# A change to a kernel

A Trainium2 kernel in raw Bass. Each change is traced through the code before it is run; then its result is given, and at the end why.

## The inputs

The reference program's inputs, by name, type and shape:

~~~text
L0_attn_hidden_states: float32 [1, 1024, 256]
L0_attn_ln1_w: float32 [256]
L0_attn_W_in: float32 [256, 770]
L0_attn_conv_w: float32 [4, 512]
L0_attn_conv_b: float32 [512]
L0_attn_dt_bias: float32 [2]
L0_attn_A_log: float32 [2]
L0_attn_D: float32 [2]
L0_attn_norm_w: float32 [256]
L0_attn_W_out: float32 [256, 256]
L0_attn_ln2_w: float32 [256]
L0_attn_w1: float32 [256, 1024]
L0_attn_w3: float32 [256, 1024]
L0_attn_w2: float32 [1024, 256]
L0_ffn_factors: float32 [8, 256, 256]
L0_ffn_bias: float32 [256]
L1_attn_W_Q: float32 [32, 256, 64]
L1_attn_W_K: float32 [8, 256, 64]
L1_attn_W_V: float32 [8, 256, 64]
L1_attn_W_O: float32 [8, 64, 256]
L1_ffn_gate_w: float32 [8, 256]
L1_ffn_w1: float32 [8, 704, 256]
L1_ffn_w3: float32 [8, 704, 256]
L1_ffn_w2: float32 [8, 256, 704]
~~~

## The kernel

This version passes the check below. Parts that the changes do not touch are left out, as marked.

~~~python
from contextlib import ExitStack
import numpy as np
import concourse.bass as bass
from concourse import mybir
F32 = mybir.dt.float32
F32R = mybir.dt.float32r
BF16 = mybir.dt.bfloat16
I32 = mybir.dt.int32
U32 = mybir.dt.uint32
ALU = mybir.AluOpType
ACT = mybir.ActivationFunctionType
AX_X = mybir.AxisListType.X
P = 128
T = 1024
TT = T // P
D = 256
KD = D // P
GT = 4
GROUPS = TT // GT
GW = GT * P
# ... lines 21 to 28 left out
HEADS = 8
DH = 64
QH = 32 // HEADS
QKV = HEADS * DH
QB = QKV // P
E = 8
I = 704
IH = I // 2
IB = (I + P - 1) // P
ILAST = I - (IB - 1) * P
# ... lines 39 to 45 left out
C_IDENT, C_LE, C_GT, C_LT, C_ONES, C_NEGS, C_NEGA, C_IOTA = 0, 128, 256, 384, 512, 640, 768, 896
C_TOKEN = C_IOTA + 24
N_CONST = C_TOKEN + TT + 1
def build(nc, x_in, small_in, const_in, w_in, w_out, f_w13, f_w2, factors, ffn_bias, wq, wk, wv, wo,
          gate, m_w1, m_w3, m_w2, m_w2t, out):
    slots_in = nc.dram_tensor("expert_in", [SLOT_TILES * P, SLOT_W], F32, kind="Internal").ap()
    with ExitStack() as ctx:
        def sb(name, cols, dt=F32):
            return ctx.enter_context(nc.sbuf_tensor(name, [P, cols], dt))
        def sem(name):
            return ctx.enter_context(nc.semaphore(name))
        def view(tensor, start, *dims):
            n = int(np.prod(dims))
            a = tensor[:, start:start + n]
            if len(dims) == 2:
                return a.rearrange("p (a b) -> p a b", a=dims[0])
            if len(dims) == 3:
                return a.rearrange("p (a b c) -> p a b c", a=dims[0], b=dims[1])
            return a
        def overlay(name, below, cols):
            with ExitStack() as scope:
                if below:
                    scope.enter_context(nc.sbuf_tensor(name + "_below", [P, below], F32))
# ... lines 69 to 74 stand in the diff
                 for name, below in (("qkv_w_hi", WQ_AT + KD * QKV), ("qkv_w_lo", FAC_AT + KD * D))]
        hT_lo = view(overlay("hT_lo", WQ_AT + QH * KD * QKV + KD * T, KD * T), 0, KD, T)
        A_AT = WQ_AT + QH * KD * QKV + 2 * KD * T
        ffn_a = [view(overlay(name, A_AT + i * FB * GW, FB * GW), 0, FB, GW) for i, name in enumerate(("ffn_a_hi", "ffn_a_lo"))]
        early = sb("early", 2 * E * KD * I)
        k_lo = view(overlay("k_lo", QB * T, QB * T), 0, QB, T)
        fw13_split = [view(overlay(name, below, 2 * KD * FF), 0, 2 * KD, FF)
                      for name, below in (("ffn_w_hi", E * IB * D - 2 * KD * FF), ("ffn_w_lo", 0))]
        fw2_split = [view(overlay(name, below, FB * D), 0, FB, D)
                     for name, below in (("ffn_w2_hi", 2 * KD * FF + FB * D), ("ffn_w2_lo", 2 * KD * FF))]
        mid = sb("mid", E * IB * D)
        at = 0
        win_sb = view(early, at, KD, N_IN); at += FAC_AT
        fac_sb = view(early, at, RANK, KD * D); at += RANK * KD * D
        wq_sb = view(early, at, QH, KD * QKV); at += QH * KD * QKV
        zs = view(early, at, KD, T); kv_at = at; at += KD * T
        yg = view(early, at, KD, T); at += KD * T
        xpad = view(early, at, CONV_BLOCKS, T + TAPS - 1)
        at += CONV_BLOCKS * (T + TAPS - 1)
        cv = view(early, at, CONV_BLOCKS, T)
        at += CONV_BLOCKS * T
        assert at <= 2 * E * KD * I
# ... lines 97 to 102 stand in the diff
        fw13 = mid[:, at:at + 2 * KD * FF].rearrange("p (w k n) -> p w k n", w=2, k=KD); at += 2 * KD * FF
        fw2 = view(mid, at, FB, D); at += FB * D
        wout_sb = view(mid, at, KD, D); at += KD * D
        tok = view(mid, at, 2, 2 * P); at += 4 * P
        ddx = view(mid, at, 2, H_SSD * P); at += 4 * P
        ramp = view(mid, at, 2, H_SSD * P); at += 4 * P
        decays = view(mid, at, 2, 4 * P); at += 8 * P
        mt = view(mid, at, 2, H_SSD * P); at += 4 * P
        ce = view(mid, at, 2, H_SSD * P); at += 4 * P
        sq = view(mid, at, 2, H_SSD * P); at += 4 * P
        state = view(mid, at, 2, H_SSD, P); at += 2 * H_SSD * P
        assert at <= E * IB * D
        qT = view(mid, 0, QB, T)
        v_sb = view(mid, 2 * QB * T, TT, QKV)
        ew2 = view(mid, 0, E, IB * D)
        q_hi, q_lo = (view(overlay(name, 5120 + i * QB * P, QB * P), 0, QB, P) for i, name in enumerate(("q_hi", "q_lo")))
        work = sb("work", 7 * 1024)
        wo_sb = view(work, 6144, QB, D)
# ... lines 121 to 123 left out
        eg = view(work, at, 2, IH); at += I
        ea = view(work, at, 2, I); at += 2 * I
# ... lines 126 to 129 left out
        ident, le_m, gt_m, lt_m, ones = (cst[:, c:c + P] for c in (C_IDENT, C_LE, C_GT, C_LT, C_ONES))
# ... lines 131 to 149 left out
        nmax = sb("nmax", TT * HEADS)
        psums = sb("psums", TT * HEADS)
        pinv = sb("pinv", TT * HEADS)
# ... lines 153 to 157 left out
        base_e = view(dts_t, 0, TT + 1, E)
# ... lines 159 to 174 left out
        with nc.sbuf_tensor("rows", [P, 2 * TT * D + KD * T + TT * SLOT_W], F32) as rows_t:
# ... lines 176 to 181 left out
        zT = view(hT_t, 1024, QB, P)
        routed_T = view(hT_t, 1536, 2, KD * P)
        probs = [work[:, b * 1024:(b + 1) * 1024] for b in range(3)] + [hT_t[:, 0:1024]]
        pT = [work[:, 3072:4096], work[:, 4096:5120], xn_t[:, 0:1024], xn_t[:, 1024:2048]]
        split_t = sb("split", 4 * KD * I, F32R)
        split_w = [[view(split_t, (w * 2 + part) * KD * I, KD, I) for part in range(2)] for w in range(2)]
        xsT_t = sb("xsT", 4 * D, F32R)
        xsT = [[view(xsT_t, (2 * part + b) * D, KD, P) for b in range(2)] for part in range(2)]
        ps = ctx.enter_context(nc.psum_tensor("ps", [P, 8, 512], F32))
# ... lines 191 to 196 left out
        s_e13, s_e2 = sem("expert_w13_loaded"), sem("expert_w2_loaded")
# ... lines 198 to 200 left out
        s_var, s_rstd, s_hh, s_tr, s_hT = (sem(n) for n in (
            "variance", "rstd", "normalised", "transposed", "feature_major"))
# ... lines 203 to 210 left out
            "y_sum", "state_sum", "state", "y_gated", "y_squared", "square_sum"))
        s_yv, s_yr = sem("y_variance"), sem("y_rstd")
        s_wn = sem("wout_scaled")
        s_mo, s_r2 = sem("mixer_out"), sem("mixer_residual")
        s_xr = sem("x_plus_residual")
        s_gu, s_sg, s_fa, s_fo, s_x1 = (sem(n) for n in (
            "ffn_gate_up", "ffn_silu", "ffn_act", "ffn_out", "x1"))
        s_fsum, s_wqsum = sem("factors_summed"), sem("wq_summed")
        s_xb, s_mx, s_x2 = sem("x_plus_bias"), sem("mixing"), sem("x2")
        s_qkv, s_qa, s_qd = sem("qkv"), sem("qkv_scalar"), sem("qkv_vector")
# ... lines 221 to 227 stand in the diff
        s_slots, s_scat, s_table, s_dest = sem("slots"), sem("scattered"), sem("tile_table"), sem("destinations")
        s_now, s_idle = sem("slot_tails_ready"), sem("pool_waited")
        s_xs = [sem(f"slot_tile_loaded{b}") for b in range(2)]
        s_ext, s_exT, s_eg, s_eu, s_esg, s_ea = (sem(n) for n in (
            "slot_tile_transposed", "slot_tile_T", "expert_gate", "expert_up", "expert_silu", "expert_act"))
        s_eat, s_eaa, s_ead, s_ey, s_eyc = (sem(n) for n in (
            "act_transposed", "act_T_scalar", "act_T_vector", "expert_y", "expert_y_copied"))
        s_eys = sem("expert_y_scattered")
        s_xhi, s_eid = sem("slot_tile_hi"), sem("tile_experts")
        s_hTlo, s_fwhi, s_fwlo = sem("feature_major_lo"), sem("ffn_w_hi"), sem("ffn_w_lo")
# ... lines 238 to 250 left out
        def vector_fills(q):
            return sum(is_k(i) or i % 2 == 1 for i in range(q + 1))
        def qv_dst(q):
            g, j = divmod(q, 12)
            if j < 4:
                return qT[:, j, g * GW:(g + 1) * GW], float(DH) ** -0.5
            return v_sb[:, g * GT + j - 8, :], 1.0
        PAIRS = HEADS // 2
        STEPS = TT * PAIRS
        def k_parts(q):
# ... lines 261 to 266 stand in the diff
        def score_row(u):
            at = score_banks(u)
            return ps[:, at:at + 2, :].rearrange("p a b -> p (a b)")[:, 0:(u // HEADS + 1) * P]
        block = ctx.enter_context(nc.Block())
        PH_MIX, PH_FFN, PH_FAC, PH_ATT, PH_MOE = range(5)
        NORMS = [(PH_MIX, 0), (PH_MIX, 1), (PH_FFN, 0), (PH_FFN, 1), (PH_FAC, 0), (PH_ATT, 0), (PH_FAC, 1), (PH_ATT, 1)]
        def norms_to(ph, g):
            return NORMS.index((ph, g)) + 1
        def mixer_bank(t):
            return ps[:, 3 + t // 2, (t % 2) * D:(t % 2 + 1) * D]
        def mixing_bank(t):
            at = (t % 2) * D
            return ps[:, 2 + t // 2 if t < GT else (t - GT) // 2, at:at + D]
# ... lines 280 to 283 left out
        def _(sp):
            xv = x_in.rearrange("(t p) d -> p t d", p=P)
            for g in range(GROUPS):
                sp.dma_start(x[:, g * GT:(g + 1) * GT, :], xv[:, g * GT:(g + 1) * GT, :]).then_inc(s_x[g], 16)
# ... lines 288 to 294 left out
            sp.dma_start(gate_sb, gate).then_inc(s_gate, 16)
            sp.wait_ge(s_pad, 1)
            for e in range(E):
                sp.dma_start(slots_in[e * T:(e + 1) * T, :].rearrange("(t p) w -> p t w", p=P),
                             pad[:, :].unsqueeze(1).broadcast_to([P, TT, SLOT_W])).then_inc(s_padded, 16)
            sp.dma_start(slots_in[E * T:, :], pad[:, :]).then_inc(s_padded, 16)
            sp.wait_ge(s_r2, TT)
            for dst, w in zip(qkv_src[1:], (wk, wv)):
                sp.dma_start(dst, w.rearrange("p k n -> p (k n)")).then_inc(s_kv, 16)
            sp.wait_ge(s_x1, TT)
# ... lines 305 to 311 stand in the diff
                sp.dma_start(ew3[:, e], m_w3[:, e]).then_inc(s_e13, 16)
            sp.dma_start(out[T:, :], pad[:, 0:D]).then_inc(s_out, 16)
# ... lines 314 to 320 stand in the diff
            sp.wait_ge(s_sc, TT * HEADS)
# ... lines 322 to 327 stand in the diff
            sp.dma_start(mid[0:ILAST, :].rearrange("p (e r) -> p e r", e=E)[:, :, (IB - 1) * D:],
                         m_w2t).then_inc(s_e2, 16)
            sp.wait_ge(s_x3, TT)
            sp.dma_start(out[(TT - 1) * P:T, :], x[:, TT - 1, :]).then_inc(s_out, 16)
            def load_slots(i, b):
                tile = nc.sync.value_load(region[0:1, bass.ds(i, 1)], min_val=0, max_val=SLOT_TILES - 1)
                sp.dma_start(xs[:, b], slots_in[bass.ts(tile, P), :]).then_inc(s_xs[b], 16)
            sp.wait_ge(s_table, 1)
            sp.wait_ge(s_scat, TOP * TT * 16)
            for b in range(2):
# ... lines 338 to 348 left out
        def _(pool):
            n_pool = [0]
            def link(ins):
                n_pool[0] += 1
                ins.then_inc(s_pool, 1)
                pool.wait_ge(s_pool, n_pool[0])
# ... lines 355 to 362 left out
            def along(a):
                return a.unsqueeze(2).broadcast_to([P, H_SSD, P])
            def rstds(ph, g):
                pool.wait_ge(s_var, norms_to(ph, g))
                c = slice(g * GT, (g + 1) * GT)
# ... lines 368 to 377 left out
            for r in range(1, RANK):
                link(nc.gpsimd.tensor_tensor(fac_sb[:, 0], fac_sb[:, 0], fac_sb[:, r], ALU.add))
            nc.gpsimd.tensor_scalar(fac_sb[:, 0], fac_sb[:, 0], float(1.0 / np.sqrt(RANK)), None,
                                    ALU.mult).then_inc(s_fsum, 1)
            for c in range(TT):
# ... lines 383 to 387 left out
                nc.gpsimd.tensor_tensor(by_head(ramp[:, b]), le_m.unsqueeze(1).broadcast_to([P, H_SSD, P]),
# ... lines 389 to 395 left out
                if c < TT - 1:
                    nc.gpsimd.tensor_tensor(by_head(ddx[:, b]), tok[:, b, 0:P].unsqueeze(1).broadcast_to([P, H_SSD, P]),
# ... lines 398 to 408 left out
            for t in range(TT):
                pool.wait_ge(s_r2, t + 1)
                nc.gpsimd.tensor_tensor(x[:, t, :], x[:, t, :], xn[:, t, :], ALU.add).then_inc(s_xr, 1)
            pool.wait_ge(s_wq, 16)
            for r in range(1, QH):
                ins = nc.gpsimd.tensor_tensor(wq_sb[:, 0], wq_sb[:, 0], wq_sb[:, r], ALU.add)
# ... lines 415 to 418 left out
            for g in range(GROUPS):
                rstds(PH_FAC, g)
                for t in range(g * GT, (g + 1) * GT):
                    pool.wait_ge(s_hh, GT * (norms_to(PH_FAC, g) - 1) + t % GT + 1)
                    nc.gpsimd.tensor_tensor(x[:, t, :], x[:, t, :], bias_sb[:, :], ALU.add).then_inc(s_xb, 1)
                rstds(PH_ATT, g)
            def split_queries(m):
                i, pair = divmod(m, PAIRS)
                if m >= PAIRS:
                    pool.wait_ge(s_sc, 2 * (m - PAIRS) + 2)
                q = qT[:, pair, i * P:(i + 1) * P]
                nc.gpsimd.tensor_copy(q_hi[:, pair, :], q).then_inc(s_qhi, 1)
                pool.wait_ge(s_qhi, m + 1)
                nc.gpsimd.tensor_tensor(q_lo[:, pair, :], q, q_hi[:, pair, :].bitcast(F32),
# ... lines 433 to 435 left out
            pool.wait_ge(s_qa, scalar_fills(QB - 1))
            pool.wait_ge(s_qd, vector_fills(QB - 1))
            for m in range(HEADS // 2):
                split_queries(m)
            for i in range(TT + 2):
                if i + 1 < TT:
                    for pair in range(2):
                        split_queries((i + 1) * HEADS // 2 + pair)
                if i >= 2:
                    t = i - 2
                    pool.wait_ge(s_slots, t + 1)
# ... lines 447 to 456 left out
                if i + 1 < TT:
                    if i >= 2:
                        pool.wait_ge(s_scat, (i - 1) * TOP * 16)
                    for pair in range(2, 4):
                        split_queries((i + 1) * HEADS // 2 + pair)
            def return_rows(i, b, first=False):
# ... lines 463 to 467 left out
                nc.gpsimd.indirect_dma_start(
                    out=out, out_offset=bass.IndirectOffsetOnAxis(ap=dest_now[:, b:b + 1], axis=0),
                    in_=ey[:, b], in_offset=None, compute_op=ALU.add).then_inc(s_eys, 16)
# ... lines 471 to 478 left out
        def _(act):
            n_act = [0]
            def link(ins):
                n_act[0] += 1
                ins.then_inc(s_act, 1)
                act.wait_ge(s_act, n_act[0])
            def feature_major(ph, g, scale_col=None):
                act.wait_ge(s_tr, norms_to(ph, g))
                for k in range(KD):
                    dst = (hT_hi if ph in (PH_FFN, PH_ATT) else hT)[:, k, g * GW:(g + 1) * GW]
                    if scale_col is None:
                        last = nc.scalar.copy(dst, ps[:, k, :])
# ... lines 491 to 498 left out
            nc.scalar.activation(psums[:, 0:1], mhalf[:, 0:1], ACT.Copy)
# ... lines 500 to 502 left out
            def projected(q):
# ... lines 504 to 508 left out
                else:
                    c = fb - 2
                    nc.scalar.copy(xpad[:, c, TAPS - 1 + g * GW:TAPS - 1 + (g + 1) * GW], bank)
# ... lines 512 to 541 left out
            def chunk(c):
# ... lines 543 to 546 left out
                nc.scalar.copy(tok[:, b], ps[:, 0, 0:2 * P]).then_inc(s_tok, 1)
# ... lines 548 to 558 left out
            for f in range(FB):
                c = slice(f * P, (f + 1) * P)
                nc.scalar.copy(fw13_split[0][:, :, c], w13[:, :, c]).then_inc(s_fwhi, 1)
            act.wait_ge(s_mo, TT)
            nc.scalar.copy(fw2_split[0], fw2).then_inc(s_f2hi, 1)
            feature_major(PH_FFN, 0, C_LN2)
            def act_hi(q):
                act.wait_ge(s_fa, q + 1)
                nc.scalar.copy(ffn_a[0][:, q % FB, :], ffn_act[q % 2]).then_inc(s_ahi, 1)
            for q in range(GROUPS * FB):
                if FB + 2 <= q < FB + 5:
# ... lines 570 to 573 left out
                    nc.scalar.copy(qkv_w[0][:, q - FB - 2, :], qkv_src[q - FB - 2]).then_inc(s_pwhi, 1)
# ... lines 575 to 586 left out
            for q in range(FILLS):
# ... lines 588 to 591 left out
                if is_k(q):
                    act.wait_ge(s_qkv, q + 1)
                    nc.scalar.copy(k_parts(q)[0], ps[:, 2 + q % 6, :]).then_inc(s_qa, 1)
                elif q % 2 == 0:
                    act.wait_ge(s_qkv, q + 1)
                    dst, scale = qv_dst(q)
                    nc.scalar.activation(dst, ps[:, 2 + q % 6, :], ACT.Copy, scale=scale).then_inc(s_qa, 1)
            def attend(u):
                i, n = divmod(u, HEADS)
                w = (i + 1) * P
                act.wait_ge(s_max, u + 1)
                if u >= 4:
                    act.wait_ge(s_pt, u - 3)
# ... lines 605 to 621 stand in the diff
                    act.wait_ge(s_lg, i - 1)
                nc.scalar.copy(routed_T[:, i % 2], ps[:, 6 + i % 2, 0:D]).then_inc(s_rTc, 1)
            def logits_exp(i):
# ... lines 625 to 645 stand in the diff
                nc.scalar.activation(eg, ps[:, 0:2, 0:IH], ACT.Silu).then_inc(s_esg, 1)
            def expert_aT(i, b):
                act.wait_ge(s_eat, i + 1)
                nc.scalar.copy(eaT[:, b, 0:4, :].rearrange("p a b -> p (a b)"), ps[:, 4, :]).then_inc(s_eaa, 1)
            def expert_y(i, b, first=False):
                act.wait_ge(s_ey, i + 1)
                act.wait_ge(s_now, i + 1)
                if not first:
                    act.wait_ge(s_eys, 16 * (i - 1))
                nc.scalar.activation(ey[:, b], ps[:, 6, 0:D], ACT.Copy, scale=w_now[:, b:b + 1]).then_inc(s_eyc, 1)
            def weights_hi(e, w):
                nc.scalar.copy(split_w[w][0].rearrange("p k n -> p (k n)").unsqueeze(1),
                               (ew1, ew3)[w][:, bass.ds(e, 1), :]).then_inc(s_whi[w], 1)
            def expert_of(i):
                return nc.scalar.value_load(eid[0:1, bass.ds(i, 1)], min_val=0, max_val=E - 1)
            def slot_tile_hi(i, b):
                act.wait_ge(s_ext, i + 1)
                nc.scalar.copy(xsT[0][b], ps[:, 7, 0:D].rearrange("p (k t) -> p k t", k=KD)).then_inc(s_xhi, 1)
            def next_weights(i, first=False):
# ... lines 665 to 672 left out
                nc.scalar.copy(idle_act[:, 0:1], mhalf[:, 0:1])
                weights_hi(e, 1)
            act.wait_ge(s_eid, 1)
            act.wait_ge(s_e13, 2 * E * 16)
            act.wait_ge(s_out, (TT + 1) * 16)
            act.wait_ge(s_lg, TT)
            nc.scalar.copy(idle_act[:, 1:2], mhalf[:, 0:1])
# ... lines 680 to 702 left out
        def _(dve):
            n_dve = [0]
            def link(ins):
                n_dve[0] += 1
                ins.then_inc(s_dve, 1)
                dve.wait_ge(s_dve, n_dve[0])
            V = nc.vector
            def variances(ph, src, g, given=0):
                for t in range(g * GT + given, (g + 1) * GT):
                    if ph == PH_FFN:
                        dve.wait_ge(s_r2, t + 1)
                    elif ph == PH_FAC:
                        dve.wait_ge(s_x1, t + 1)
                    elif ph == PH_ATT:
# ... lines 717 to 719 left out
                for t in range(g * GT, (g + 1) * GT):
                    ins = V.bn_aggr(mv[:, t, :], stats[:, t, :])
                link(ins)
                c = slice(g * GT, (g + 1) * GT)
                if ph == PH_FFN:
                    link(V.tensor_tensor(veps2[:, c], mv[:, c, 0], mv[:, c, 0], ALU.mult))
                    V.scalar_tensor_tensor(veps[:, c], mv[:, c, 1], EPS, veps2[:, c], ALU.add,
                                           ALU.add).then_inc(s_var, 1)
                else:
                    V.tensor_scalar(veps[:, c], mv[:, c, 1], EPS, None, ALU.add).then_inc(s_var, 1)
            def normalise(ph, src, g):
                dve.wait_ge(s_rstd, norms_to(ph, g))
                for t in range(g * GT, (g + 1) * GT):
# ... lines 733 to 743 left out
            for g in range(GROUPS):
                c = slice(g * GT, (g + 1) * GT)
# ... lines 746 to 748 left out
                V.tensor_scalar(veps2[:, c], veps2[:, c], EPS, None, ALU.add).then_inc(s_var2, 1)
                dve.wait_ge(s_rstd2, g + 1)
                link(V.tensor_tensor(rstd2[:, c], rstd2[:, c], rstd[:, c], ALU.mult))
                for t in range(g * GT, (g + 1) * GT):
# ... lines 753 to 758 left out
            V.tensor_copy(ident_b[:, :], ident)
# ... lines 760 to 767 left out
            def row(c):
                return small[:, c:c + H_SSD].unsqueeze(1).broadcast_to([P, TT, H_SSD])
            dve.wait_ge(s_dtp, 1)
            link(V.tensor_tensor(dts[6], ps[:, 6, 64:64 + TT * H_SSD].rearrange("p (t h) -> p t h", h=H_SSD),
                                 row(C_DTB), ALU.add))
            V.scalar_tensor_tensor(dts_t[:, 48:64], dts_t[:, 96:112], -1.0, dts_t[:, 96:112], ALU.mult,
                                   ALU.min).then_inc(s_dtv, 1)
            def convolve(g):
                dve.wait_ge(s_evac, (g + 1) * CONV_BLOCKS)
                for k in range(TAPS - 1):
                    for c in range(CONV_BLOCKS):
# ... lines 779 to 781 left out
                        V.scalar_tensor_tensor(a, xpad[:, c, k + g * GW:k + (g + 1) * GW],
                                               small[:, C_CONVW + 4 * c + k:C_CONVW + 4 * c + k + 1], a,
                                               ALU.mult, ALU.add).then_inc(s_conv, 1)
            convolve(0)
            dve.wait_ge(s_dta, 1)
            V.tensor_scalar(dts[4], dts[3], 1.0, None, ALU.add).then_inc(s_dtv, 1)
            dve.wait_ge(s_dtv, 2)
            link(V.tensor_scalar(dts[7], dts[4], -1.0, None, ALU.add))
            link(V.tensor_scalar(dts[8], dts[7], 0.0, None, ALU.is_equal))
            link(V.tensor_tensor(dts[7], dts[7], dts[8], ALU.add))
            link(V.reciprocal(dts[9], dts[7]))
            dve.wait_ge(s_dta, 3)
            link(V.tensor_tensor(dts[9], dts[9], dts[5], ALU.mult))
            link(V.tensor_tensor(dts[9], dts[9], dts[8], ALU.add))
            link(V.tensor_tensor(dts[9], dts[9], dts[3], ALU.mult))
            V.scalar_tensor_tensor(dts_t[:, 0:16], dts_t[:, 96:112], 0.0, dts_t[:, 144:160], ALU.max,
                                   ALU.add).then_inc(s_dtv, 1)
            dve.wait_ge(s_dtv, 3)
            link(V.tensor_scalar(ea_log[:, :], ea_log[:, :], -1.0, None, ALU.mult))
            V.tensor_tensor(dts[1], dts[0], ea_log[:, :].unsqueeze(1).broadcast_to([P, TT, H_SSD]),
# ... lines 802 to 817 left out
            for c in range(TT):
                b = c % 2
                if c < TT - 1:
                    masked(c + 1)
                    dve.wait_ge(s_st, c + 1)
                    for h in range(H_SSD):
                        if c == 0:
                            last = V.tensor_copy(state[:, 1, h], ps[:, 5, h * P:(h + 1) * P])
                        else:
                            dve.wait_ge(s_state, c)
                            last = V.scalar_tensor_tensor(state[:, 1 - b, h], state[:, b, h], dec[:, 1, c, h:h + 1],
                                                          ps[:, 5, h * P:(h + 1) * P], ALU.mult, ALU.add)
                    last.then_inc(s_state, 1)
                dve.wait_ge(s_y, c + 1)
                for h in range(H_SSD):
                    ins = V.scalar_tensor_tensor(
                        yg[:, h, c * P:(c + 1) * P], cv[:, 0, c * P:(c + 1) * P], small[:, C_D + h:C_D + h + 1],
                        ps[:, 3 + b, h * P:(h + 1) * P], ALU.mult, ALU.add)
# ... lines 836 to 839 left out
            V.tensor_scalar(veps2[:, :], ps[:, 7, 0:TT], 1.0 / D, EPS, ALU.mult, ALU.add).then_inc(s_yv, 1)
            dve.wait_ge(s_yr, 1)
            def mixer_residual(t):
                dve.wait_ge(s_mo, t - t % 2 + 2)
                V.scalar_tensor_tensor(xn[:, t, :], mixer_bank(t), rstd2[:, t:t + 1], xn[:, t, :],
                                       ALU.mult, ALU.add).then_inc(s_r2, 1)
            def feature_major_lo(ph, g):
                dve.wait_ge(s_hT, norms_to(ph, g))
                c = slice(g * GW, (g + 1) * GW)
# ... lines 849 to 856 left out
            def ffn_w_lo(f):
                dve.wait_ge(s_fwhi, f + 1)
                c = slice(f * P, (f + 1) * P)
# ... lines 860 to 885 left out
            def ffn_residual(tiles):
                for t in tiles:
                    dve.wait_ge(s_fo, t + 1)
                    dve.wait_ge(s_xr, t + 1)
                    V.tensor_tensor(x[:, t, :], x[:, t, :], ps[:, 6 + t % 2, 0:D], ALU.add).then_inc(s_x1, 1)
            def mixing_residual(tiles):
                for t in tiles:
                    dve.wait_ge(s_mx, t - t % 2 + 2)
                    dve.wait_ge(s_xb, t + 1)
                    V.tensor_tensor(x[:, t, :], x[:, t, :], mixing_bank(t), ALU.add).then_inc(s_x2, 1)
            for t in range(GT):
# ... lines 897 to 900 left out
            variances(PH_FFN, xn, 0, given=GT - 1)
            for t in range(GT, TT):
# ... lines 903 to 911 left out
            ffn_residual(range(GT))
# ... lines 913 to 915 left out
            ffn_residual(range(GT, TT - 2))
            mixing_residual(range(GT))
# ... lines 918 to 924 left out
            for q in range(FILLS):
                if q == 4:
                    mixing_residual(range(GT, TT))
# ... lines 928 to 931 left out
                    feature_major_lo(PH_ATT, 1)
                if is_k(q):
                    dve.wait_ge(s_qa, scalar_fills(q))
                    hi, lo = k_parts(q)
                    V.tensor_tensor(lo, ps[:, 2 + q % 6, :], hi.bitcast(F32), ALU.subtract).then_inc(s_qd, 1)
                elif q % 2:
                    dve.wait_ge(s_qkv, q + 1)
                    dst, scale = qv_dst(q)
                    V.tensor_scalar(dst, ps[:, 2 + q % 6, :], scale, None, ALU.mult).then_inc(s_qd, 1)
# ... lines 941 to 953 stand in the diff
            iota_e = iota[:, 0:E].unsqueeze(1).broadcast_to([P, TOP, E])
            def route_variance(t):
                dve.wait_ge(s_x3, t + 1)
                link(V.bn_stats(stats[:, t, :], x[:, t, :]))
                link(V.bn_aggr(mv[:, t, :], stats[:, t, :]))
                V.tensor_scalar(veps[:, t:t + 1], mv[:, t, 1:2], EPS, None, ALU.add).then_inc(s_var, 1)
            def route_normalise(t):
                dve.wait_ge(s_rstd, GROUPS * PH_MOE + t + 1)
                V.tensor_scalar(hh[:, t, :], x[:, t, :], mv[:, t, 0:1], rstd[:, t:t + 1],
                                ALU.subtract, ALU.mult).then_inc(s_hh, 1)
            def route_max(t):
                dve.wait_ge(s_lg, t + 1)
                V.tensor_reduce(rs[0][:, t:t + 1], ps[:, 6 + t % 2, D:D + E], AX_X, ALU.max,
                                negate=True).then_inc(s_lmax, 1)
            def route_choice(t):
                dve.wait_ge(s_lexp, t + 1)
                link(V.reciprocal(rs[2][:, t:t + 1], rs[1][:, t:t + 1]))
                link(V.tensor_scalar(prob_e[:, t, :], prob_e[:, t, :], rs[2][:, t:t + 1], None, ALU.mult))
                link(V.max(top_v[:, t, :], prob_e[:, t, :]))
                link(V.max_index(top_i[:, t, :], top_v[:, t, :], prob_e[:, t, :]))
                link(V.tensor_copy(top_f[:, t, :], top_i[:, t, 0:TOP]))
                link(V.tensor_tensor(onehot[:, t], iota_e, top_f[:, t, :].unsqueeze(2).broadcast_to([P, TOP, E]),
                                     ALU.is_equal))
                V.tensor_tensor(chosen[:, t, :], onehot[:, t, 0, :], onehot[:, t, 1, :],
                                ALU.add).then_inc(s_chosen, 1)
            def route_tail(t):
                V.tensor_copy(slot_rows[:, t, D:D + 1], cst[:, C_TOKEN + t:C_TOKEN + t + 1])
                V.tensor_copy(slot_rows[:, t, D + 1:D + 2], top_f[:, t, 0:1])
                link(V.tensor_tensor(rs[3][:, t:t + 1], top_v[:, t, 0:1], top_v[:, t, 1:2], ALU.add))
                link(V.reciprocal(rs[4][:, t:t + 1], rs[3][:, t:t + 1]))
                V.tensor_scalar(slot_rows[:, t, D + 2:], top_v[:, t, 0:TOP], rs[4][:, t:t + 1], None, ALU.mult)
            def route_slots(t):
                dve.wait_ge(s_cnt, t + 1)
# ... lines 987 to 1017 stand in the diff
            link(V.tensor_tensor(prob_e, rs[9].unsqueeze(2).broadcast_to([P, E, TT]),
                                 rs[8].unsqueeze(1).broadcast_to([P, E, TT]), ALU.is_gt))
            link(V.tensor_reduce(rs[9], prob_e, AX_X, ALU.add))
            link(V.tensor_tensor_scan(rs[8], cst[:, C_ONES:C_ONES + E], rs[9], 0.0, ALU.mult, ALU.add))
            link(V.tensor_tensor(ecmp, iota.unsqueeze(2).broadcast_to([P, 24, E]),
                                 rs[8].unsqueeze(1).broadcast_to([P, 24, E]), ALU.is_ge))
            link(V.tensor_reduce(eid_f, ecmp, AX_X, ALU.add))
            link(V.tensor_tensor(ecmp, ecmp, rs[9].unsqueeze(1).broadcast_to([P, 24, E]), ALU.mult))
            first_tile = bias_sb[:, 192:216]
            link(V.tensor_reduce(first_tile, ecmp, AX_X, ALU.add))
            V.tensor_scalar(eid[:, :], eid_f, float(E - 1), None, ALU.min).then_inc(s_eid, 1)
            link(V.scalar_tensor_tensor(first_tile, eid_f, float(TT), first_tile, ALU.mult, ALU.subtract))
            link(V.tensor_tensor(first_tile, first_tile, iota, ALU.add))
# ... lines 1031 to 1046 left out
            def weights_lo(i, w, e):
                dve.wait_ge(s_whi[w], i + 1)
                hi, lo = (a.rearrange("p k n -> p (k n)").unsqueeze(1) for a in split_w[w])
                V.tensor_tensor(lo, (ew1, ew3)[w][:, bass.ds(e, 1), :], hi.bitcast(F32),
# ... lines 1051 to 1053 left out
            def slot_tails(i, b, first=False):
# ... lines 1055 to 1059 left out
                V.tensor_tensor(w_now[:, b:b + 1], w_first[:, now], w_second[:, now], ALU.add).then_inc(s_now, 1)
# ... lines 1061 to 1094 left out
        def _(pe):
            mm = nc.tensor.matmul
            def transposes(ph, g):
# ... lines 1098 to 1103 left out
                for t in range(g * GT, (g + 1) * GT):
                    pe.wait_ge(s_hh, GT * before + t % GT + 1)
                    for k in range(KD):
                        last = nc.tensor.transpose(ps[:, k, (t % GT) * P:(t % GT + 1) * P],
                                                   hh[:, t, k * P:(k + 1) * P], ident)
# ... lines 1109 to 1133 left out
            def front(c):
                cols = slice(c * P, (c + 1) * P)
# ... lines 1136 to 1138 left out
                if c in (0, GT):
                    pe.wait_ge(s_xbc, (c // GT + 1) * CONV_BLOCKS)
                if c >= 1:
                    pe.wait_ge(s_tok, c)
                for k in range(2):
                    last = nc.tensor.transpose(ps[:, 0, k * P:(k + 1) * P], cv[:, k, cols], ident)
# ... lines 1145 to 1193 left out
            def mixing(g):
                pe.wait_ge(s_fsum, 1)
                pe.wait_ge(s_hT, norms_to(PH_FAC, g))
                for t in range(g * GT, (g + 1) * GT):
# ... lines 1198 to 1203 left out
            for g in range(GROUPS):
# ... lines 1205 to 1221 left out
                for t in range(g * GT, (g + 1) * GT):
# ... lines 1223 to 1226 left out
                    if t % GT == 0:
                        pe.wait_ge(s_ahi, (g + 1) * FB)
                        pe.wait_ge(s_f2lo, 1)
                    for part, (pw, pa) in enumerate(W_PARTS):
                        if t % GT == 0 and pa:
                            pe.wait_ge(s_alo, (g + 1) * FB)
                        for f in range(FB):
                            last = mm(ps[:, 6 + t % 2, 0:D], ffn_a[pa][:, f, (t % GT) * P:(t % GT + 1) * P],
# ... lines 1235 to 1239 left out
            for q in range(GROUPS * 12):
                g, j = divmod(q, 12)
# ... lines 1242 to 1249 left out
                if q == 0:
                    pe.wait_ge(s_x2, GT)
# ... lines 1252 to 1259 left out
                for part, (pw, ph) in enumerate(W_PARTS):
                    if j == 0 and ph:
                        pe.wait_ge(s_hTlo, GROUPS + g + 1)
                    for k in range(KD):
# ... lines 1264 to 1268 left out
                        else:
                            t = g * GT + j - 8
# ... lines 1271 to 1273 left out
            pe.wait_ge(s_qa, scalar_fills(FILLS - GT - 1))
            pe.wait_ge(s_qd, vector_fills(FILLS - GT - 1))
            def scores(m):
                i, pair = divmod(m, PAIRS)
                if i >= GT:
                    pe.wait_ge(s_pr, 2 * m)
                elif m >= 2:
                    pe.wait_ge(s_pr, 2 * (m - 1))
                pe.wait_ge(s_qs, m + 1)
                banks = [score_banks(2 * m + h) for h in range(2)]
                diag, c = i // GT, (i % GT) * P
                for h in range(2):
                    mm(ps[:, banks[h] + diag, c:c + P], ident_b[:, :], neg_a[:, :], start=True, stop=True, skip_group_check=True)
                for part, (q, k) in enumerate(((q_hi, k_hi), (q_lo, k_hi), (q_hi, k_lo))):
                    for a in range(diag + 1):
                        w = min((i + 1) * P - a * 512, 512)
                        for h in range(2):
                            half = slice(h * DH, (h + 1) * DH)
                            last = mm(ps[:, banks[h] + a, 0:w], q[half, pair, :], k[half, pair, a * 512:a * 512 + w],
                                      start=(part == 0 and a < diag), stop=(part == 2), skip_group_check=True)
                            if part == 2 and a == diag:
# ... lines 1295 to 1312 stand in the diff
                        last = mm(ps[h * DH:(h + 1) * DH, 6 + i % 2, pair * P:(pair + 1) * P],
# ... lines 1314 to 1319 stand in the diff
                    last = mm(ps[:, 6 + i % 2, 0:D], zT[:, c, :], wo_sb[:, c, :], start=(c == 0), stop=(c == QB - 1))
                last.then_inc(s_ao, 1)
            pe.wait_ge(s_wo, 16)
            def route_transposed(i):
                pe.wait_ge(s_hh, TT * PH_MOE + i + 1)
                for k in range(KD):
                    last = nc.tensor.transpose(ps[:, 6 + i % 2, k * P:(k + 1) * P], hh[:, i, k * P:(k + 1) * P], ident)
                last.then_inc(s_rT, 1)
            def route_logits(i):
                pe.wait_ge(s_rTc, i + 1)
                for k in range(KD):
                    last = mm(ps[:, 6 + i % 2, D:D + E], routed_T[:, i % 2, k * P:(k + 1) * P], gate_sb[:, k, :],
                              start=(k == 0), stop=(k == KD - 1))
                last.then_inc(s_lg, 1)
            def route_counts(i):
                pe.wait_ge(s_chosen, i + 1)
# ... lines 1336 to 1362 stand in the diff
                    last = nc.tensor.transpose(ps[:, 7, k * P:(k + 1) * P], xs[:, b, k * P:(k + 1) * P], ident)
                last.then_inc(s_ext, 1)
            def expert_up(i, b):
                pe.wait_ge(s_exT, i + 1)
                for w, done in enumerate((s_eg, s_eu)):
                    pe.wait_ge(s_wlo[w], i + 1)
                    for a in range(2):
                        for k in range(KD):
                            for px, pw in PARTS:
                                last = mm(ps[:, 2 * w + a, 0:IH], xsT[px][b][:, k, :],
# ... lines 1373 to 1375 left out
            def expert_aT(i, b):
                pe.wait_ge(s_ea, i + 1)
                for c in range(IB):
                    w = min(P, I - c * P)
                    last = nc.tensor.transpose(ps[0:w, 4 + c // 4, (c % 4) * P:(c % 4 + 1) * P],
                                               ea[:, b, c * P:c * P + w], ident)
                last.then_inc(s_eat, 1)
            def expert_down(i, b, first=False):
# ... lines 1384 to 1389 left out
                for c in range(IB):
                    w = min(P, I - c * P)
                    last = mm(ps[:, 6, 0:D], eaT[0:w, b, c, :], we[0:w, c, :], start=(c == 0), stop=(c == IB - 1))
                last.then_inc(s_ey, 1)
            pe.wait_ge(s_e13, 2 * E * 16)
# ... lines 1395 to 1430 left out
def kernel(**inputs):
# ... lines 1432 to 1438 left out
    small = np.concatenate(
# ... lines 1440 to 1442 left out
        + [np.broadcast_to(a[n][None, :], (P, H_SSD)) for n in ("L0_attn_dt_bias", "L0_attn_A_log", "L0_attn_D")],
        axis=1)
    heads_q = a["L1_attn_W_Q"].reshape(HEADS, QH, KD, P, DH).transpose(3, 1, 2, 0, 4).reshape(P, QH, KD * QKV)
    def heads(w):
        return w.reshape(HEADS, KD, P, DH).transpose(2, 1, 0, 3).reshape(P, KD, QKV)
    def expert_up(w):
        return w.transpose(2, 0, 1).reshape(KD, P, E, I).transpose(1, 2, 0, 3).reshape(P, E, KD * I)
    w2 = a["L1_ffn_w2"].transpose(0, 2, 1)
    full = (IB - 1) * P
    data = {
# ... lines 1453 to 1460 left out
        "ffn_bias": np.broadcast_to(a["L0_ffn_bias"][None, :], (P, D)),
# ... lines 1462 to 1467 left out
        "m_w3": expert_up(a["L1_ffn_w3"]),
# ... lines 1469 to 1481 left out
~~~

## The check

Each version is built for the chip and then run in the instruction-level simulator with its race detector on. The run must end, and the outputs must be finite and agree with the reference within bounds. A version can fail by a data race, a semaphore race, a deadlock, NaN or inf, wrong values, a read of memory that it has not written, or a refusal by the build. The simulator fills memory that was never written with NaN and refuses most reads of bytes that still belong to an earlier tile. The race detector takes semaphore waits and drains, with what follows from them, as order. Queue order serves between TensorE's matmuls and transposes, except in the row-tile case below; on another engine it does not order a compute instruction's write after an earlier compute instruction's read, whatever the distance. It also counts as data races, when nothing orders them, two engines on one PSUM bank and 32-partition quadrant, reads included; two matmuls from different row tiles of one tiling mode into one bank and quadrant; and two Pool instructions in which different Q7 cores both read or both write the same 16 partitions, the cores being counted from each operand's start partition. A wait on an engine's compute instruction covers its earlier compute instructions. Most reads of SBUF or PSUM bytes last written under another tensor's name are refused, padding included.

## Change 1, to the kernel above

~~~diff
--- before.py
+++ after.py
@@ -69,6 +69,7 @@
                 return scope.enter_context(nc.sbuf_tensor(name, [P, cols], F32R))
         K_AT = 2 * E * KD * I - QB * T
         k_hi = view(overlay("k_hi", K_AT, QB * T), 0, QB, T)
+        R_AT = K_AT - 2 * QB * P
         FAC_AT = -(-KD * N_IN // 8) * 8
         WQ_AT = FAC_AT + RANK * KD * D
         qkv_w = [view(overlay(name, below, 3 * KD * QKV), 0, 3, KD * QKV)
@@ -97,6 +98,8 @@
         mixed_w = view(early, FAC_AT, KD, D)
         ffn_act = [early[:, i * GW:(i + 1) * GW] for i in range(2)]
         qkv_src = [early[:, c:c + KD * QKV] for c in (WQ_AT, kv_at, kv_at + KD * QKV)]
+        inv_rows = early[:, R_AT:R_AT + QB * P]
+        inv_cols = early[:, R_AT + QB * P:K_AT]
         ew1 = view(early, 0, E, KD * I)
         ew3 = view(early, E * KD * I, E, KD * I)
         at = 0
@@ -221,7 +224,8 @@
         s_qhi, s_qs = sem("q_hi"), sem("q_split")
         s_sc, s_max, s_pr, s_pt, s_pT, s_pv = (sem(n) for n in (
             "scores", "row_max", "exponentials", "probs_transposed", "pT", "attended"))
-        s_pinv, s_pn = sem("sum_reciprocal"), sem("probs_normalised")
+        s_pinv, s_inv_tr, s_inv = sem("sum_reciprocal"), sem("reciprocals_transposed"), sem("reciprocal_rows")
+        s_pTv, s_cnt_read = sem("pT_vector"), sem("counts_read")
         s_zT, s_ao, s_x3 = sem("zT"), sem("attn_out"), sem("x3")
         s_rT, s_rTc, s_lg, s_lmax, s_lexp, s_chosen, s_cnt = (sem(n) for n in (
             "routed_transposed", "routed_T", "logits", "logit_max", "logit_exp", "chosen", "counts"))
@@ -261,6 +265,9 @@
             g, j = divmod(q, 12)
             c = slice(g * GW, (g + 1) * GW)
             return k_hi[:, j - 4, c], k_lo[:, j - 4, c]
+        WIDE = GT * HEADS
+        def pT_banks(u):
+            return 4 if u >= WIDE else 4 + u % 2
         def score_banks(u):
             m, h = divmod(u, 2)
             return 2 * h if m // PAIRS >= GT else 2 * (m % 2) + h
@@ -305,7 +312,8 @@
             sp.dma_start(wo_sb, wo.rearrange("(c p) n -> p c n", p=P)).then_inc(s_wo, 16)
             sp.wait_ge(s_qa, scalar_fills(FILLS - 1))
             sp.wait_ge(s_qd, vector_fills(FILLS - 1))
-            early_w3 = (K_AT - E * KD * I) // (KD * I)
+            early_w3 = (R_AT - E * KD * I) // (KD * I)
+            below_k = -(-(K_AT - E * KD * I) // (KD * I))
             for e in range(E):
                 sp.dma_start(ew1[:, e], m_w1[:, e]).then_inc(s_e13, 16)
             for e in range(early_w3):
@@ -314,7 +322,7 @@
             for t in range(TT - 1):
                 sp.wait_ge(s_x3, t + 1)
                 sp.dma_start(out[t * P:(t + 1) * P, :], x[:, t, :]).then_inc(s_out, 16)
-            for e in range(early_w3, E):
+            for e in range(below_k, E):
                 pairs_over = -(-(E * KD * I + (e + 1) * KD * I - K_AT) // T)
                 sp.wait_ge(s_sc, (TT - 1) * HEADS + 2 * min(pairs_over, PAIRS))
                 sp.dma_start(ew3[:, e], m_w3[:, e]).then_inc(s_e13, 16)
@@ -322,6 +330,9 @@
             below_v = 2 * QB * T // (IB * D)
             for e in range(below_v):
                 sp.dma_start(ew2[:, e, 0:(IB - 1) * D], m_w2[:, e]).then_inc(s_e2, 16)
+            sp.wait_ge(s_zT, TT)
+            for e in range(early_w3, below_k):
+                sp.dma_start(ew3[:, e], m_w3[:, e]).then_inc(s_e13, 16)
             sp.wait_ge(s_pv, TT * HEADS // 2)
             for e in range(below_v, E):
                 sp.dma_start(ew2[:, e, 0:(IB - 1) * D], m_w2[:, e]).then_inc(s_e2, 16)
@@ -605,17 +616,16 @@
                 nc.scalar.activation(probs[u % 4][:, 0:w], score_row(u), ACT.Exp, bias=nmax[:, u:u + 1],
                                      accum_out=psums[:, u:u + 1]).then_inc(s_pr, 1)
             def probs_feature_major(u):
-                w = (u // HEADS + 1) * P
+                w = min((u // HEADS + 1) * P, 512)
                 act.wait_ge(s_pt, u + 1)
                 if u >= 4:
                     act.wait_ge(s_pv, u // 2 - 1)
-                nc.scalar.copy(pT[u % 4][:, 0:w],
-                               ps[:, 4:6, :].rearrange("p a b -> p (a b)")[:, 0:w]).then_inc(s_pT, 1)
-            def z_feature_major(i):
-                act.wait_ge(s_pv, (i + 1) * HEADS // 2)
+                nc.scalar.copy(pT[u % 4][:, 0:w], ps[:, pT_banks(u), 0:w]).then_inc(s_pT, 1)
+            def reciprocal_rows(i):
+                act.wait_ge(s_inv_tr, i + 1)
                 if i >= 1:
-                    act.wait_ge(s_ao, i)
-                nc.scalar.copy(zT.rearrange("p a b -> p (a b)"), ps[:, 6 + i % 2, :]).then_inc(s_zT, 1)
+                    act.wait_ge(s_zT, i)
+                nc.scalar.copy(inv_rows, ps[:, 6 + (i + 1) % 2, :]).then_inc(s_inv, 1)
             def routed_feature_major(i):
                 act.wait_ge(s_rT, i + 1)
                 if i >= 2:
@@ -625,21 +635,25 @@
                 act.wait_ge(s_lmax, i + 1)
                 nc.scalar.activation(prob_e[:, i, :], ps[:, 6 + i % 2, D:D + E], ACT.Exp, bias=rs[0][:, i:i + 1],
                                      accum_out=rs[1][:, i:i + 1]).then_inc(s_lexp, 1)
-            for m in range(STEPS + 7):
+            for m in range(STEPS + 6):
                 i, rel = divmod(m, PAIRS)
-                if rel == 2 and 1 <= i <= TT:
-                    z_feature_major(i - 1)
+                wide = 2 * m > WIDE
+                if rel == 1 and i >= 2:
+                    logits_exp(i - 2)
                 if 1 <= m <= STEPS:
                     probs_feature_major(2 * m - 2)
+                if rel == 2 and 1 <= i <= TT:
+                    reciprocal_rows(i - 1)
                 if rel == 0 and i >= 2:
                     routed_feature_major(i - 2)
-                if rel == 1 and i >= 2:
-                    logits_exp(i - 2)
+                if wide and m <= STEPS:
+                    probs_feature_major(2 * m - 1)
                 if m < STEPS:
                     attend(2 * m)
+                if 1 <= m and not wide:
+                    probs_feature_major(2 * m - 1)
+                if m < STEPS:
                     attend(2 * m + 1)
-                if 1 <= m <= STEPS:
-                    probs_feature_major(2 * m - 1)
             def expert_silu(i):
                 act.wait_ge(s_eg, i + 1)
                 act.wait_ge(s_ea, i)
@@ -941,13 +955,26 @@
             def row_max(u):
                 dve.wait_ge(s_sc, u + 1)
                 V.tensor_reduce(nmax[:, u:u + 1], score_row(u), AX_X, ALU.max, negate=True).then_inc(s_max, 1)
-            def normalised(u):
-                w = (u // HEADS + 1) * P
-                dve.wait_ge(s_pr, u + 1)
-                V.reciprocal(pinv[:, u:u + 1], psums[:, u:u + 1]).then_inc(s_pinv, 1)
-                dve.wait_ge(s_pinv, u + 1)
-                V.tensor_scalar(probs[u % 4][:, 0:w], probs[u % 4][:, 0:w], pinv[:, u:u + 1], None,
-                                ALU.mult).then_inc(s_pn, 1)
+            def probs_feature_major(u):
+                w = (u // HEADS + 1) * P - 512
+                dve.wait_ge(s_pt, u + 1)
+                dve.wait_ge(s_pv, u // 2 - 1)
+                V.tensor_copy(pT[u % 4][:, 512:512 + w], ps[:, 5, 0:w]).then_inc(s_pTv, 1)
+            def reciprocals(i):
+                dve.wait_ge(s_pr, (i + 1) * HEADS)
+                c = slice(i * HEADS, (i + 1) * HEADS)
+                if i >= 1:
+                    dve.wait_ge(s_inv_tr, i)
+                link(V.reciprocal(pinv[:, c], psums[:, c]))
+                V.tensor_copy(inv_cols.rearrange("p (n d) -> p n d", n=HEADS),
+                              pinv[:, c].unsqueeze(2).broadcast_to([P, HEADS, DH])).then_inc(s_pinv, 1)
+            def attended_normalised(i):
+                dve.wait_ge(s_inv, i + 1)
+                dve.wait_ge(s_pv, (i + 1) * PAIRS)
+                if i >= 1:
+                    dve.wait_ge(s_ao, i)
+                V.tensor_tensor(zT.rearrange("p a b -> p (a b)"), ps[:, 6 + i % 2, :], inv_rows,
+                                ALU.mult).then_inc(s_zT, 1)
             def add_attention(i):
                 dve.wait_ge(s_ao, i + 1)
                 V.tensor_tensor(x[:, i, :], x[:, i, :], ps[:, 6 + i % 2, 0:D], ALU.add).then_inc(s_x3, 1)
@@ -987,31 +1014,38 @@
                 before = ps[:, 6 + t % 2, D + E:D + 2 * E]
                 totals = ps[:, 6 + t % 2, D + 2 * E:D + 3 * E]
                 V.tensor_tensor(rank_e[:, t, :], base_e[:, t, :], before, ALU.add)
-                link(V.tensor_tensor(base_e[:, t + 1, :], base_e[:, t, :], totals, ALU.add))
+                V.tensor_tensor(base_e[:, t + 1, :], base_e[:, t, :], totals, ALU.add).then_inc(s_cnt_read, 1)
+                dve.wait_ge(s_cnt_read, t + 1)
                 link(V.tensor_tensor(slot_e[:, t], onehot[:, t],
                                      rank_e[:, t, :].unsqueeze(1).broadcast_to([P, TOP, E]), ALU.mult))
                 link(V.tensor_reduce(slot_f[:, t, :], slot_e[:, t], AX_X, ALU.add))
                 V.tensor_copy(slot_i[:, t, :], slot_f[:, t, :]).then_inc(s_slots, 1)
             link(V.tensor_scalar(base_e[:, 0, :], iota[:, 0:E], float(T), None, ALU.mult))
-            for m in range(STEPS + 7):
+            for m in range(STEPS + 6):
                 i, rel = divmod(m, PAIRS)
-                if rel == 2 and i >= 2:
-                    route_slots(i - 2)
+                wide = WIDE < 2 * m <= 2 * STEPS
+                if wide:
+                    probs_feature_major(2 * m - 2)
+                if rel == 0 and i >= 2:
+                    route_normalise(i - 2)
                 if rel == 1 and i >= 2:
-                    route_max(i - 2)
-                if 1 <= m <= STEPS:
-                    normalised(2 * m - 2)
-                    normalised(2 * m - 1)
+                    route_choice(i - 2)
+                if m < STEPS:
+                    row_max(2 * m)
+                    row_max(2 * m + 1)
+                if wide:
+                    probs_feature_major(2 * m - 1)
+                if rel == 0 and 1 <= i <= TT:
+                    reciprocals(i - 1)
+                if rel == 2 and 1 <= i <= TT:
+                    attended_normalised(i - 1)
                 if rel == 3 and 1 <= i <= TT:
                     add_attention(i - 1)
                     route_variance(i - 1)
-                if m < STEPS:
-                    row_max(2 * m)
-                    row_max(2 * m + 1)
-                if rel == 3 and 1 <= i <= TT:
-                    route_normalise(i - 1)
+                if rel == 0 and i >= 2:
+                    route_max(i - 2)
                 if rel == 1 and i >= 2:
-                    route_choice(i - 2)
+                    route_slots(i - 2)
                     route_tail(i - 2)
             link(V.tensor_scalar(rs[8], iota[:, 0:E], float(P), None, ALU.mult))
             link(V.scalar_tensor_tensor(rs[9], iota[:, 0:E], -float(T), base_e[:, TT, :], ALU.mult, ALU.add))
@@ -1295,18 +1329,24 @@
                                 last.then_inc(s_sc, 1)
             def probs_transposed(u):
                 i, n = divmod(u, HEADS)
-                pe.wait_ge(s_pn, u + 1)
-                if u >= 1:
+                pe.wait_ge(s_pr, u + 1)
+                if u >= WIDE:
                     pe.wait_ge(s_pT, u)
+                    if u > WIDE:
+                        pe.wait_ge(s_pTv, u - WIDE)
+                elif u >= 2:
+                    pe.wait_ge(s_pT, u - 1)
                 for j in range(i + 1):
-                    last = nc.tensor.transpose(ps[:, 4 + j // 4, (j % 4) * P:(j % 4 + 1) * P],
+                    last = nc.tensor.transpose(ps[:, pT_banks(u) + j // 4, (j % 4) * P:(j % 4 + 1) * P],
                                                probs[u % 4][:, j * P:(j + 1) * P], ident)
                 last.then_inc(s_pt, 1)
             def attended(m):
-                i, pair = divmod(m, HEADS // 2)
+                i, pair = divmod(m, PAIRS)
                 pe.wait_ge(s_pT, 2 * m + 2)
-                if pair == 0 and i >= 2:
-                    pe.wait_ge(s_slots, i - 1)
+                if 2 * m >= WIDE:
+                    pe.wait_ge(s_pTv, 2 * m + 2 - WIDE)
+                if pair == 0 and i >= 1:
+                    pe.wait_ge(s_inv, i)
                 for j in range(i + 1):
                     for h in range(2):
                         n = 2 * pair + h
@@ -1314,6 +1354,14 @@
                                   v_sb[:, j, n * DH:(n + 1) * DH], pT[(2 * m + h) % 4][:, j * P:(j + 1) * P],
                                   start=(j == 0), stop=(j == i))
                 last.then_inc(s_pv, 1)
+            def reciprocals_transposed(i):
+                pe.wait_ge(s_pinv, i + 1)
+                if i >= 1:
+                    pe.wait_ge(s_cnt_read, i)
+                for pair in range(PAIRS):
+                    last = nc.tensor.transpose(ps[:, 6 + (i + 1) % 2, pair * P:(pair + 1) * P],
+                                               inv_cols[:, pair * P:(pair + 1) * P], ident)
+                last.then_inc(s_inv_tr, 1)
             def attention_out(i):
                 pe.wait_ge(s_zT, i + 1)
                 for c in range(QB):
@@ -1336,27 +1384,31 @@
                 mm(ps[:, 6 + i % 2, D + E:D + 2 * E], lt_m, chosen[:, i, :], start=True, stop=True)
                 mm(ps[:, 6 + i % 2, D + 2 * E:D + 3 * E], ones, chosen[:, i, :], start=True, stop=True).then_inc(s_cnt, 1)
             pe.wait_ge(s_gate, 32)
-            for m in range(STEPS + 7):
+            for m in range(STEPS + 6):
                 i, rel = divmod(m, PAIRS)
                 if m < STEPS:
                     scores(m)
                 if m == 1:
                     pe.wait_ge(s_qa, scalar_fills(FILLS - 1))
                     pe.wait_ge(s_qd, vector_fills(FILLS - 1))
-                if 1 <= m <= STEPS:
-                    probs_transposed(2 * m - 2)
+                if rel == 2 and 1 <= i <= TT:
+                    reciprocals_transposed(i - 1)
+                if rel == 3 and 1 <= i <= TT:
+                    attention_out(i - 1)
                 if rel == 0 and i >= 2:
                     route_transposed(i - 2)
+                if 1 <= m <= WIDE // 2:
+                    probs_transposed(2 * m - 2)
+                if 1 <= m <= STEPS:
+                    probs_transposed(2 * m - 1)
+                if rel == 1 and i >= 2:
+                    route_counts(i - 2)
                 if 2 <= m <= STEPS + 1:
                     attended(m - 2)
-                if 1 <= m <= STEPS:
-                    probs_transposed(2 * m - 1)
-                if rel == 2 and 1 <= i <= TT:
-                    attention_out(i - 1)
                 if rel == 0 and i >= 2:
                     route_logits(i - 2)
-                if rel == 1 and i >= 2:
-                    route_counts(i - 2)
+                if WIDE // 2 <= m < STEPS:
+                    probs_transposed(2 * m)
             def expert_x(i, b):
                 pe.wait_ge(s_xs[b], 8 * (i - b) + 16)
                 for k in range(KD):
~~~

### Trace

1. Inventory, in diff order.
- Overlay hunk: adds `R_AT = K_AT - 2 * QB * P`.
- Views: `inv_rows`, `inv_cols` in `early`.
- Semaphores: `s_pn` goes; `s_inv_tr`, `s_inv`, `s_pTv`, `s_cnt_read` come.
- Helpers: `WIDE`, `pT_banks`.
- SP: `ew3` loads are re-split, with a new wait on `s_zT`.
- ACT: the pT copy is capped at 512 columns; `reciprocal_rows` replaces `z_feature_major`; the loop is reordered and ends at STEPS+6.
- DVE: `normalised` goes; `probs_feature_major`, `reciprocals`, `attended_normalised` come; `route_slots` signals `s_cnt_read`; the loop is reordered.
- PE: transposes wait on `s_pr`, the pT banks alternate, `reciprocals_transposed` writes bank 6+(i+1)%2, the loop is reordered.

2. Space in `early`. Its width is 2·8·2·704 = 22528, so K_AT = 18432 and R_AT = 17408. `inv_rows` is 17408..17920, `inv_cols` 17920..18432. `early_w3` = 6144//1408 = 4 and `below_k` = ceil(7168/1408) = 6. Expert 4 is 16896..18304, expert 5 is 18304..19712. Both now load after `sp.wait_ge(s_zT, TT)`. The eighth zT follows `s_inv` 8, which follows `s_inv_tr` 8, and it also waits on `s_pv` 32, so k_hi, `inv_rows` and `inv_cols` are all finished with. Experts 6 and 7 keep the `s_sc` wait. Total 16 loads, so `s_e13` still reaches 2·E·16.

3. Do score or pT banks collide? Scores use banks 0..3. For u < 32, pT uses bank 4+u%2 and PE waits `s_pT` ≥ u-1, which covers copy u-2 on that bank. At u = 32, `s_pT` ≥ 32 covers every narrow copy. At u = 33, `s_pT` ≥ 33 and `s_pTv` ≥ 1. ACT reads bank 4 and DVE reads bank 5, width 640-512 = 128 at i = 4 and 512 at i = 7. These are separate banks.

4. Are pT contents ordered? Attended(16) waits `s_pT` 34 and `s_pTv` 2, both halves of u = 32 and 33. Overwrites wait `s_pv` ≥ u//2-1 on both engines, which covers the reader of u-4. `attend(u)` still waits `s_pt` ≥ u-3 before reusing a probs buffer, and no DVE rewrite of probs remains.

5. Banks 6 and 7. At I = 2: step 8 runs route_transposed(0) and route_logits(0) in bank 6, step 9 route_counts(0) in bank 6. Step 10 runs reciprocals_transposed(1) into bank 6+2%2 = 6, after `pe.wait_ge(s_cnt_read, i)` with i = 1. That increment sits on the second PSUM read, and the wait covers the first too. Attended tile 2, pair 0, waits `s_inv` ≥ 2, so ACT has read bank 6. Bank 7 holds tile 1 until DVE's zT multiply, then `attention_out` waits `s_zT`. No two engines meet. That multiply has one PSUM input (`ps`) and one SBUF input (`inv_rows`), which the Trainium skill's PSUM page allows for VectorE.

6. Small buffers. `inv_cols` is rewritten after `s_inv_tr` ≥ i; pinv is linked before the copy. `inv_rows` is rewritten after `s_zT` ≥ i. zT is rewritten after `s_ao` ≥ i. Each new name is written in full before it is read. Orientation: `inv_cols` transposed puts 1/sum for head 2·pair+h at partition half h, column q, matching the attended layout.

7. Deadlock? PE's u sequence: step 16 gives 30, 31, 32; step 17 gives 33, 34; step 31 gives 61, 62; step 32 gives 63. At step 17, PE u = 33 needs ACT and DVE copies of 32, both first or nearly first in that step; ACT's `logits_exp(2)` needs route_max(2) from step 16. DVE's route_choice(2) needs that exp. PE route_counts follows. DVE row_max(34) needs scores(17), already issued. PE u = 34 needs copies of 33, then `attend(34)`. At step 18, reciprocals_transposed(3) needs `s_cnt_read` 3, from route_slots(2) in step 17. In the last trips, step 34 does reciprocals_transposed(7), step 35 attention_out(7), 36 and 37 route tile 7. No cycle appears on the printed lines.

8. Reordered DVE routing calls. Which results relied on the old order? Removed:
`if rel == 2 and i >= 2: route_slots(i - 2)`, one step after `route_choice(i - 2)` and `route_tail(i - 2)` at rel 1. So `V.tensor_copy(slot_i...).then_inc(s_slots, 1)` came after tail(t), and a wait on `s_slots` covered the tail's writes.
New: `route_slots(i - 2)` then `route_tail(i - 2)`, both rel 1. At step 9, `s_slots` becomes 1, and only then DVE writes `slot_rows[:, 0, D:D + 1]`, `D + 1:D + 2` and `slot_rows[:, 0, D + 2:]`.

9. Who reads `slot_rows`? Pool does `pool.wait_ge(s_slots, t + 1)` and then the scatter counted by `s_scat`. The scatter's own lines (447 to 456) are left out, but rows of width SLOT_W with token, expert and weights in the tail reach `slots_in` through it; SP later loads them under `s_scat` alone. Could another wait cover the tail? The tail's last write, `V.tensor_scalar(slot_rows[:, t, D + 2:], ...)`, carries no increment, so only a later DVE increment could cover it. For a middle tile t = 2 (Pool i = 4), a hidden wait on the variance of tile 3 might come between, if placed before the scatter.

10. Last trip, t = 7, Pool i = 9: DVE does route_slots(7) then route_tail(7) at step 37. All variances and `s_hh` are past. The next DVE increments, apart from its own links, come in the closing chain up to `s_eid`. For the old order the scatter's read of `slot_rows` needed nothing beyond `s_slots`, and Pool is unchanged. So the scatter's read of `slot_rows[:, 7, D:]` is unordered with those DVE writes. Five DVE operations, two linked, still run while Pool wakes. This place stands open.

11. Remaining: `s_cnt_read` in route_slots also orders rank_e for the linked multiply. `route_normalise` moved to the next rel 0, still behind `s_rstd`. Both close.

12. Weighing. Banks, pT halves, reciprocals and the loop tails hold. The fault is `route_tail` falling behind the `s_slots` increment that released the scatter. It is a missing order on every schedule. The remaining doubt is the left-out Pool lines. Forecast: a data race on the tail columns of `slot_rows` between VectorE writes and the Pool scatter DMA.

Verdict before the run: it fails with a data race (chance of passing: 9 in 100).

### Result

The version failed with a data race.

~~~text
RaceCondition: Single-core race (core 0)
READ(rows) without proper synchronization with prior op WRITE(rows) which is DVE instruction #357, but this READ is only synchronized with DVE instructions through #356. The current op is SDMA packets on SWDGE queue 0 (qPoolDynamic) engines 0,1,2,3,4,5,6,7,8,9,10,11,12,13,14,15 (#0 on engine 0).
Prior Instruction I-2342 : DVE TensorCopy out=[dt.float32@rows_set+6400:[[8224, 128], [1, 1]]] in=[dt.float32@cst_set+920:[[929, 128], [1, 1]]] 
Current Instruction I-446 :  PL DMACopy out=[dt.float32@expert_in_set:[[260, 8320], [1, 260]]] in=[dt.float32@rows_set+6144:[[8224, 128], [1, 260]], dt.uint32@slot_i_set:[[16, 128], [1, 1]], R[Pool_last_index_444]] queue=qPoolDynamic mode=Copy oob_is_err=True cce_op=AluOpType.bypass single_packet=False ant_dge_precooked=False  update:S[scattered]+=16
~~~

## Trying a fix

Steps 8 to 12 found it. DVE #357 copies `cst` column 920 (C_TOKEN, tile 0) to `rows` column 6400, which is 6144+D. The scatter reads 260 columns from 6144, synchronized only through #356, the `s_slots` copy. `route_tail` must precede that increment.

~~~diff
--- before.py
+++ after.py
@@ -1046,6 +1046,6 @@
                     route_max(i - 2)
                 if rel == 1 and i >= 2:
+                    route_tail(i - 2)
                     route_slots(i - 2)
-                    route_tail(i - 2)
             link(V.tensor_scalar(rs[8], iota[:, 0:E], float(P), None, ALU.mult))
             link(V.scalar_tensor_tensor(rs[9], iota[:, 0:E], -float(T), base_e[:, TT, :], ALU.mult, ALU.add))
~~~

With `route_tail(t)` first, the `s_slots` increment follows all three tail writes, so the Pool wait covers them for every tile. Besides `cst`, the tail needs only `top_f` and `top_v`, linked in `route_choice`, and its two links wait on nothing but DVE, so no cycle arises. `s_cnt_read` comes later but keeps its count. The remaining risk is a second fault hidden behind this race, likely in left-out Pool lines. Chance of passing: 87 in 100.

The patched version passed the check.

The pass confirms that tail before slots removes the reported race, and no second fault showed in the simulator; the patched version was not run on a chip. The patch cures the fault and keeps the rest of the change, `route_slots` in the same trip included. Its cost is that `s_cnt_read` and `s_slots` now also come after the five tail operations. No hunk was tested alone.

## Why change 1 failed

By the check's rule a wait on an engine's compute instruction covers that engine's earlier compute instructions, never its later ones. Before the change `route_slots` ran one step after `route_tail`, so the `s_slots` increment covered the tail.

The DMA page of the Trainium skill says SDMA engines do not wait on semaphores; any wait happens on the issuing sequencer. On a chip the scatter may therefore carry tail columns that the kernel has not yet written (not run). Nothing orders that read after the tail writes.

The trace in hindsight. Steps 8 and 9 decided it: step 8 named the tail writes of tile 0 after `s_slots` becomes 1, and step 9 the Pool scatter. One clause of step 9 is false: SP does not load the slots under `s_scat` alone, since `sp.wait_ge(s_table, 1)` stands before that wait. It does not touch the fault, which lies between DVE and the scatter.

Steps 9 and 10 inferred the scatter's read from left-out Pool lines, and the message then showed it. Step 10 looked to tile 7 for certainty; the reported pair is already at tile 0, so no left-out wait covered the tail there. The patched version keeps the bank, reciprocal, pT and loop-tail changes and passes, which settles for the checker the closings of steps 2 to 7.

To carry over. When calls on one engine are reordered, list every buffer that a consumer reads after each semaphore, and check that each of that engine's compute writes to it still precedes an increment, carried by a compute instruction or a drain of that engine, that the consumer waits for before the read, including writes that carry no increment of their own.
